# A change to a kernel

A Trainium2 kernel in raw Bass. Each change is traced through the code before it is run; then its result is given, and at the end why.

## The inputs

The reference program's inputs, by name, type and shape:

~~~text
x: float32 [4, 512, 128]
ctx_1024: float32 [4, 32, 128]
mask_SxS2_bk0: bool [512, 32]
g_xattn: float32 [2]
g_ffn: float32 [2]
L0_xattn_Wq: float32 [128, 128]
L0_xattn_Wkv: float32 [128, 256]
L0_ffn_Wr: float32 [8, 128]
L0_ffn_Wqkv: float32 [8, 128, 384]
L0_ffn_Wo: float32 [8, 128, 128]
L1_xattn_Wq: float32 [128, 128]
L1_xattn_Wk: float32 [128, 128]
L1_xattn_Wv: float32 [128, 128]
L1_xattn_Wo: float32 [128, 128]
L1_ffn_ln_gamma: float32 [128]
L1_ffn_ln_beta: float32 [128]
L1_ffn_router_w: float32 [8, 128]
L1_ffn_gate_up_w: float32 [8, 768, 128]
L1_ffn_down_w: float32 [8, 128, 384]
L1_ffn_shared_gate_up_w: float32 [256, 128]
L1_ffn_shared_down_w: float32 [128, 128]
~~~

## The kernel

This version passes the check below. Parts that the changes do not touch are left out, as marked.

~~~python
from contextlib import ExitStack
import numpy as np
import concourse.bass as bass
from concourse import mybir
F32 = mybir.dt.float32
F16 = mybir.dt.float16
BF16 = mybir.dt.bfloat16
I32 = mybir.dt.int32
U32 = mybir.dt.uint32
ALU = mybir.AluOpType
ACT = mybir.ActivationFunctionType
AX = mybir.AxisListType
ds = bass.ds
P = 128
B, S, D = 4, 512, 128
T = S // P
NT = B * T
KC = 32
E = 8
J = S // E
H = 16
HD = D // H
HC = P // KC
NC = H // HC
NROT = 64
FF = 384
FC = FF // P
NF = 2 * FC
WS = 256.0
TP = 2 * P
REG = B * S + TP
TILES = (2 * B * S + E * (TP - 1)) // TP
ROUNDS = -(-TILES // 4)
TTAB = 4 * ROUNDS + 8
PAY_W = D + 3
LN_EPS = 1e-5
TOPV = -3.0e38
NQ = 2 * D + D + 1
W_QK = 0
W_GU = W_QK + E * 2 * D
W_DN = W_GU + E * 2 * FF
W_SG = W_DN + E * FC * D
W_SD = W_SG + 2 * D
W_END = W_SD + D
CH = 512
CHUNKS = -(-W_END // CH)
SH = 2
EARLY = 12
AT_ONCE = 3
WLOAD = 4
WRING = 3 * WLOAD
NX = E * B // 2
TAB_BANK = (2, 6, 5, 7)
A_EVERY = 3
A_PE = {"xt": 6, "scores": 8, "et": 10, "mix": 12, "xt2": 21, "logits": 22}
A_ACT = {"norm": 2, "xt_out": 3, "exp": 6, "et_out": 7, "norm2": 15, "xt2_out": 18, "high": 61}
A_DVE = {"stats": -23, "shift": 13, "sum": 13, "add": 18, "logits_out": 41}
A_POOL = {"rstd": -44, "rstd2": 11, "low": 28}
X_EVERY = 3
X_PE = {"project": 0, "turn": 6, "scores": 6.5, "et": 11, "mix": 14}
X_ACT = {"rows": 2, "turn_out": 4.5, "exp": 6, "et_out": 10.5, "high": 15}
X_DVE = {"rotate": 0, "max": 6, "scale": 7, "low": 16}
C_EVERY = 1
C_PE = {"first_key": -5.25, "scatter": -5.2, "keys": -5.1, "xt": 0.5, "scores": 1.6, "et": 3, "pv": 4, "ot": 5.5, "w": 6, "turn": 9.1,
        "logits": 10.5, "rank": 11.4}
C_ACT = {"early_chunk": -4.9, "keys_out": -4.8, "last_key_out": -1.95, "first_norm": -1.9, "chunk": -1.15, "norm": 1.1, "xt_out": 1.8, "exp": 3.2, "e1t": 4.5, "ont": 6.5, "norm2": 8,
         "high": 8.6, "turn_out": 10.8, "exp_logits": 11.4}
C_DVE = {"residual": -4.8, "shift": 1.9, "over_sum": 4.4, "add": 6.3, "affine": 7.6, "low": 8.9,
         "shift_logits": 10.4, "route": 10.9, "slots": 12}
C_POOL = {"rstd": -4.6, "early_low": -5.3, "low": -0.9, "rstd2": 6.5, "send": 12.5, "send2": 16.1}
C_FIRST = 3
C_ID, C_HM, C_HR, C_S, C_STP, C_EREG, C_I8, C_P8, C_2T = 0, 128, 144, 160, 208, 256, 264, 272, 280
C_END = C_2T + NT
G_ID, G_IOTA, G_TRIG, G_COMB, G_TRI, G_ONE = 0, 128, 192, 704, 832, 960
G_END = 1088
def skewed(n, every, at):
    return [(stage, i) for _, i, stage in sorted((every * i + slot, i, stage) for stage, slot in at.items() for i in range(n))]
def build(nc, x_in, ctx_in, mask_in, gx_in, gf_in, wq0_in, wkv0_in, wr0_in, wv0_in, wo0_in, wk1_in,
          wq1_in, wv1_in, wo1_in, gamma_in, beta_in, router_in, wbig_in, c32_in, c16_in, cbf_in,
          pad_in, out):
    disp = nc.dram_tensor("dispatched_rows", ((E + 1) * REG, PAY_W), F32).ap()
    ytok = nc.dram_tensor("expert_rows", (2 * B * S, D), F32).ap()
# ... lines 83 to 85 left out
    with ExitStack() as ctx:
        def sb(name, shape, dt=F32):
            return ctx.enter_context(nc.sbuf_tensor(name, shape, dt))
        def sem(name):
            return ctx.enter_context(nc.semaphore(name))
        psum = ctx.enter_context(nc.psum_tensor("bank", [P, 8 * 512], F32))
        bank = [psum[:, i * 512:(i + 1) * 512] for i in range(8)]
        x = sb("x", [P, NT, D])
        c32 = sb("c32", [P, C_END])
        c16 = sb("c16", [P, G_END], F16)
        cbf = sb("cbf", [P, 2 * P], BF16)
        ident = c32[:, C_ID:C_ID + P]
        ident16 = c16[:, G_ID:G_ID + P]
        identbf = cbf[:, 0:P]
        causal = cbf[:, P:2 * P]
        tg = sb("tanh_gates", [P, 4])
        graw = sb("graw", [P, 4])
        st = sb("bn_raw", [P, NT, 6])
        mv = sb("mean_var", [P, NT, 2])
        ve = sb("var_eps", [P, NT])
        rstd = sb("rstd", [P, NT])
        nmr = sb("minus_mean_rstd", [P, NT])
        mhalf = sb("minus_half", [P, NT])
        ctxr = sb("ctx_t", [P, B, HC, KC])
        wq0 = sb("wq0", [P, D])
        wkv0 = sb("wkv0", [P, 2 * D])
        wr0 = sb("wr0", [P, E])
        region_w = sb("region_w", [P, 2 * E * D])
        wv0 = region_w[:, 0:E * D].rearrange("p (e d) -> p e d", d=D)
        wo0 = region_w[:, E * D:2 * E * D].rearrange("p (e d) -> p e d", d=D)
        qk = region_w[:, 0:8 * D].rearrange("p (q h d) -> p q h d", q=4, h=2)
        qkt = region_w[:, E * D:E * D + 8 * P].rearrange("p (q n) -> p q n", q=4)
        wk1 = sb("wk1", [P, D])
        wq1 = sb("wq1", [P, D])
        wv1 = sb("wv1", [P, D])
# ... lines 121 to 123 left out
        router = sb("router", [P, E])
        router16 = sb("router16", [P, 2, E], F16)
        mask8 = sb("mask8", [P, T, KC], mybir.dt.uint8)
        maskf = sb("maskf", [P, T, KC])
        maskbf = sb("mask_bias", [P, T, KC], BF16)
        anyk = sb("any_key", [P, T])
        k0t = sb("k0t", [P, B * KC])
        k1t = sb("k1t", [P, B, KC])
        wk0 = sb("wq_k0", [P, B, KC])
        v0 = sb("v0", [KC, B, D])
        vblk = sb("v_blocks", [P, B, H, HD + 1])
        wf = sb("w_scaled", [P, WRING * CH])
        wh = sb("w_high", [P, CHUNKS * CH], F16)
        wl = sb("w_low", [P, CHUNKS * CH], F16)
        vwh = sb("vwo_high", [P, E, D + 1], F16)
        vwl = sb("vwo_low", [P, E, D + 1], F16)
        xh = sb("x_hat", [P, NT, D])
        region_t = sb("region_t", [P, NT * PAY_W])
        xt = region_t[:, 0:B * S].rearrange("p (b s) -> p b s", b=B)
        tab = region_t[:, 0:E * 2 * D].rearrange("p (e h d) -> p e h d", e=E, h=2)
        pay = region_t[:, :].rearrange("p (n w) -> p n w", w=PAY_W)
        es = sb("cross_sub", [P, B, T, KC])
        nm = sb("neg_max", [P, B, T])
        zs = sb("z_sum", [P, B, T])
        rz = sb("r_z", [P, B, T])
        et0 = sb("cross_e_t", [KC, B, S])
        region_s = sb("region_s", [P, 2 * NT * D], F16)
        xs = region_s[:, :].rearrange("p (h n d) -> p h n d", h=2, n=NT)
        yh = region_s[:, 0:E // 2 * B * D].rearrange("p (g b d) -> p g b d", g=E // 2, b=B)
        yl = region_s[:, E // 2 * B * D:E * B * D].rearrange("p (g b d) -> p g b d", g=E // 2, b=B)
        lg = sb("logits0", [P, T, B, E])
        region_k = sb("region_k", [P, 4, S])
        work, sel = (region_k[0:B * E, i, :] for i in range(2))
        selt = sb("chosen_t", [P, P], F16)
        esl, etl = (region_k[:, i, :].rearrange("p (q n) -> p q n", q=4) for i in (1, 2))
        vv = xh
        rpa = region_k[:, 0, 0:4 * D].rearrange("p (q h d) -> p q h d", q=4, h=2)
        top8 = sb("top8", [B * E, 8])
        pos = sb("slot_of_token", [P, T, B, E])
        region_p = sb("region_p", [P, NT * E * J // 2])
        pick = region_p[:, :].bitcast(F16).rearrange("p (n c) -> p n c", n=NT)
        a1 = region_p[:, 0:B * H * KC].rearrange("p (b c) -> p b c", b=B)
        ntt = region_p[:, B * H * KC:2 * B * H * KC].bitcast(F16).rearrange("p (h n) -> p h n", h=2)
        region_q = sb("region_q", [P, NT * E * J // 2])
        pickt = region_q[:, :].bitcast(F16).rearrange("p (n g c) -> p n g c", n=NT, g=E // 2)
        vwf = region_q[:, 0:E * (D + 1)].rearrange("p (e d) -> p e d", e=E)
        yk = region_q[:, :].rearrange("p (n w) -> p n w", n=NT)
        region_x = sb("region_x", [P, 2 * E * B * J], F16)
        xg = region_x[:, :].rearrange("p (h e b j) -> p h e b j", h=2, e=E, b=B)
        trg = sb("trig_gathered", [P, E, B, J], F16)
        rpb = sb("rope_b", [P, 4, 2, NROT])
        lsl = sb("exp_neg_logit", [P, 4])
# ... lines 176 to 179 left out
        kbl = region_p[:, B * H * KC:2 * B * H * KC].rearrange("p (b c) -> p b c", b=B)
        vrep = es[:, :, :, :].rearrange("p b t k -> p b (t k)")
        e1 = region_k[:, 0:2, :]
        e1t = region_k[:, 2:4, :]
        xf = region_x[:, :].bitcast(F32)
        xtc = xf[:, 0:2 * P].rearrange("p (r n) -> p r n", r=2)
        on = xf[:, 2 * P:4 * P].rearrange("p (r n) -> p r n", r=2)
# ... lines 187 to 225 left out
        HB = 2 * FF
# ... lines 227 to 238 left out
        gates_loaded = sem("gates_loaded")
        c16_loaded = sem("c16_loaded")
# ... lines 241 to 248 left out
        k0_out = sem("k0_out")
        v0_out = sem("v0_out")
        wqk0_made = sem("wqk0_made")
        wqk0_out = sem("wqk0_out")
        tanh_done = sem("tanh_done")
        pre0_stats = sem("pre0_stats")
        pre0_rstd = sem("pre0_rstd")
# ... lines 256 to 258 left out
        cross0_scores = sem("cross0_scores")
        cross0_shifted = sem("cross0_shifted")
        cross0_exp = sem("cross0_exp")
        cross0_exp_turned = sem("cross0_exp_turned")
        cross0_exp_out = sem("cross0_exp_out")
        cross0_mixed = sem("cross0_mixed")
        sel_stats = sem("sel_stats")
        sel_rstd = sem("sel_rstd")
        sel_normed = sem("sel_normed")
        sel_turned = sem("sel_turned")
        sel_turned_out = sem("sel_turned_out")
        sel_high = sem("sel_high")
        sel_low = sem("sel_low")
        sel_logits = sem("sel_logits")
        sel_logits_out = sem("sel_logits_out")
        w_high_done = sem("w_high_done")
        w_low_done = sem("w_low_done")
        vwo_made = sem("vwo_made")
        vwo_scaled = sem("vwo_scaled")
        vwo_split = sem("vwo_split")
        logit_rows = sem("logit_rows")
        slot_rows_made = sem("slot_rows_made")
        slot_rows_turned = sem("slot_rows_turned")
        chosen_out = sem("chosen_out")
        slots_counted = sem("slots_counted")
        one_hot_made = sem("one_hot_made")
        gathered = sem("gathered")
# ... lines 286 to 308 left out
        k1_out = sem("k1_out")
# ... lines 310 to 351 left out
        tiles = sem("tiles")
# ... lines 353 to 377 left out
        def wait(eng, s, v):
            if not isinstance(v, int) or v > 0:
                eng.wait_ge(s, v)
        block = ctx.enter_context(nc.Block())
        @block.sync
        def _(eng):
            eng.dma_start(x[:, 0:T, :], x_v[:, 0:T, :]).then_inc(x_loaded[0], 16)
            eng.dma_start(ctxr[:, :, :, :], ctx_in).then_inc(ctx_loaded, 16)
            eng.dma_start(wkv0[:, :], wkv0_in).then_inc(ctx_loaded, 16)
            eng.dma_start(wq0[:, :], wq0_in).then_inc(ctx_loaded, 16)
            for b in range(1, B):
                eng.dma_start(x[:, b * T:(b + 1) * T, :], x_v[:, b * T:(b + 1) * T, :]).then_inc(x_loaded[b], 16)
            eng.dma_start(graw[:, 0:2], gx_in.rearrange("(a n) -> a n", a=1).partition_broadcast(P)).then_inc(gates_loaded, 16)
            eng.dma_start(graw[:, 2:4], gf_in.rearrange("(a n) -> a n", a=1).partition_broadcast(P)).then_inc(gates_loaded, 16)
            eng.dma_start(wr0[:, :], wr0_in).then_inc(gates_loaded, 16)
            eng.dma_start(wv0, wv0_in).then_inc(vo0_loaded, 16)
            eng.dma_start(wo0, wo0_in).then_inc(vo0_loaded, 16)
            eng.dma_start(c16[:, :], c16_in).then_inc(c16_loaded, 16)
            eng.dma_start(cbf[:, :], cbf_in).then_inc(c16_loaded, 16)
            eng.dma_start(wk1[:, :], wk1_in).then_inc(layer1_loaded, 16)
            eng.dma_start(wq1[:, :], wq1_in).then_inc(layer1_loaded, 16)
            eng.dma_start(wv1[:, :], wv1_in).then_inc(layer1_loaded, 16)
# ... lines 400 to 432 left out
            for b in range(B):
                if b < B - 1:
                    eng.wait_ge(sum_done, b + 1)
                else:
                    eng.wait_ge(last_added, 2)
                eng.dma_start(out_v[:, b * T:(b + 1) * T, :], x[:, b * T:(b + 1) * T, :]).then_inc(stored, 16)
            eng.wait_ge(stored, 16 * B)
        @block.scalar
        def _(act):
            act.dma_start(c32[:, :], c32_in).then_inc(c32_loaded, 16)
            nc.scalar.preload_act_table(ACT.Exp)
            act.wait_ge(k0_made, 1)
            act.activation(k0t[:, :], bank[7][:, 0:B * KC], ACT.Copy).then_inc(k0_out, 1)
            act.wait_ge(wqk0_made, 1)
            act.activation(wk0[:, :, :].rearrange("p b k -> p (b k)"), bank[7][:, P:P + B * KC], ACT.Copy).then_inc(wqk0_out, 1)
            act.activation(v0[:, :, :].rearrange("p b k -> p (b k)"), bank[6][0:KC, :], ACT.Copy).then_inc(v0_out, 1)
            act.wait_ge(gates_loaded, 48)
            act.activation(tg[:, :], graw[:, :], ACT.Tanh).then_inc(tanh_done, 1)
            def normalise(b, ready, done):
                act.wait_ge(ready, b + 1)
                for t in range(b * T, (b + 1) * T):
                    last = act.activation(xh[:, t, :], x[:, t, :], ACT.Identity, bias=nmr[:, t:t + 1],
                                          scale=rstd[:, t:t + 1])
                last.then_inc(done, 1)
            def split_high(i):
                if i % WLOAD == 0:
                    act.wait_ge(w_loaded[i // WLOAD], 16)
                n = min(CH, W_END - i * CH)
                r = slice(i % WRING * CH, i % WRING * CH + n)
                act.activation(wf[:, r], wf[:, r], ACT.Copy, scale=WS).then_inc(a_link, 1)
                act.wait_ge(a_link, i + 1)
                act.activation(wh[:, i * CH:i * CH + n], wf[:, r], ACT.Copy).then_inc(w_high_done, 1)
            for stage, b in skewed(B, A_EVERY, A_ACT):
                if stage == "norm":
                    act.wait_ge(x_loaded[b], 16)
                    normalise(b, pre0_rstd, pre0_normed)
                elif stage == "norm2":
                    act.wait_ge(pre0_turned, b + 1)
                    normalise(b, sel_rstd, sel_normed)
                elif stage == "xt_out":
                    act.wait_ge(pre0_turned, b + 1)
                    act.activation(xt[:, b, :], bank[b % 2][:, :], ACT.Copy).then_inc(pre0_turned_out, 1)
                elif stage == "exp":
                    act.wait_ge(cross0_shifted, b + 1)
                    act.activation(es[:, b, :, :], es[:, b, :, :], ACT.Exp, scale=D ** -0.5).then_inc(cross0_exp, 1)
                elif stage == "et_out":
                    act.wait_ge(cross0_exp_turned, b + 1)
                    act.activation(et0[:, b, :], bank[3][0:KC, :], ACT.Copy).then_inc(cross0_exp_out, 1)
                elif stage == "high":
                    act.wait_ge(sel_normed, b + 1)
                    act.activation(xs[:, 0, b * T:(b + 1) * T, :], xh[:, b * T:(b + 1) * T, :], ACT.Copy).then_inc(sel_high, 1)
                elif stage == "xt2_out":
                    act.wait_ge(sel_turned, b + 1)
                    act.activation(xt[:, b, :], bank[b % 2][:, :], ACT.Copy).then_inc(sel_turned_out, 1)
            for i in range(AT_ONCE):
                split_high(i)
            for h in range(2):
                act.wait_ge(vwo_made, h + 1)
                act.activation(vwf[:, 4 * h:4 * h + 4, 0:D], bank[4 + h][:, :].rearrange("p (e d) -> p e d", d=D),
                               ACT.Copy, scale=WS).then_inc(vwo_scaled, 1)
            act.activation(vwf[:, :, D], wr0[:, :], ACT.Copy, scale=WS).then_inc(vwo_scaled, 1)
            act.wait_ge(vwo_scaled, 3)
            act.activation(vwh[:, :, :], vwf[:, :, :], ACT.Copy).then_inc(vwo_scaled, 1)
            act.wait_ge(kv1_made, 1)
            act.activation(k1t[:, :, :].rearrange("p b k -> p (b k)"), bank[2][:, 0:B * KC], ACT.Copy).then_inc(k1_out, 1)
            act.activation(vrep[:, :, :].rearrange("p b k -> p (b k)"), bank[3][:, :], ACT.Copy).then_inc(v1_out, 1)
            for i in range(AT_ONCE, EARLY):
                split_high(i)
            act.wait_ge(vwo_split, 1)
            for b in range(B):
                for t in range(T):
# ... lines 504 to 511 left out
            for q in range(2, 4):
                act.wait_ge(tables_made, q + 1)
                act.activation(tab[:, 2 * q:2 * q + 2, :, :].rearrange("p e h d -> p (e h d)"), bank[TAB_BANK[q]][:, :],
                               ACT.Copy, scale=1.0 / WS).then_inc(tables_out_late, 1)
            for stage, n in skewed(NX, X_EVERY, X_ACT):
                q = n % 4
                if stage == "rows":
# ... lines 519 to 523 left out
                    act.activation(vv[:, q, :], bank[n % 2][:, 2 * D:3 * D], ACT.Copy, scale=1.0 / WS)
                    act.activation(lsl[:, q:q + 1], bank[n % 2][:, 3 * D:3 * D + 1], ACT.Exp, scale=-1.0 / WS).then_inc(rows_out, 1)
                elif stage == "turn_out":
                    act.wait_ge(qk_turned, n + 1)
                    wait(act, slot_scores, n - 3)
                    act.activation(qkt[:, q, :], bank[2 + n % 2][:, 0:2 * P], ACT.Copy, scale=D ** -0.25).then_inc(qk_turned_out, 1)
                elif stage == "exp":
                    act.wait_ge(slot_max, n + 1)
# ... lines 532 to 542 left out
            for stage, t in skewed(NT, C_EVERY, C_ACT):
# ... lines 544 to 550 left out
                elif stage == "first_norm" and t == 0 or stage == "norm" and t % T == 0 and t > 0:
                    act.wait_ge(pre1_rstd, b + 1)
                    for u in range(t, t + T):
                        act.activation(xh[:, u, :], x[:, u, :], ACT.Identity, bias=nmr[:, u:u + 1],
                                       scale=rstd[:, u:u + 1]).then_inc(pre1_normed, 1)
                elif stage == "norm2" and t % T == T - 1:
                    normalise(b, ffn_rstd, ffn_normed)
# ... lines 558 to 565 left out
                elif stage == "exp":
                    act.wait_ge(cross1_shifted, t + 1)
                    act.activation(e1[:, t % 2, :], e1[:, t % 2, :], ACT.Exp, scale=HD ** -0.5).then_inc(cross1_exp, 1)
                elif stage == "xt_out":
                    act.wait_ge(pre1_turned, t + 1)
# ... lines 571 to 580 left out
                elif stage == "exp_logits" and t % T == T - 1:
                    act.wait_ge(route_shifted, b + 1)
                    act.activation(prob[:, b * T:(b + 1) * T, :], prob[:, b * T:(b + 1) * T, :], ACT.Exp,
                                   scale=1.0 / WS).then_inc(route_exp, 1)
            act.wait_ge(top2_difference, 1)
            act.activation(gexp[:, :], gexp[:, :], ACT.Exp).then_inc(top2_exp, 1)
            nc.scalar.preload_act_table(ACT.Silu)
            def shared_act(b0, b1):
                for b in range(b0, b1 + 1):
                    if b > b0:
                        act.wait_ge(sh_hidden, b)
                        act.activation(hsp[:, (b - 1) % 2, 0:S], hs[:, 2 + (b - 1) % 2, :], ACT.Copy).then_inc(sh_high, 1)
                    if b < b1:
                        act.wait_ge(sh_gate_up, 2 * b + 1)
                        wait(act, sh_hidden, b - 1)
                        act.activation(hs[:, b % 2, :], bank[2 * (b % 2)][:, :], ACT.Silu, scale=1.0 / WS).then_inc(sh_silu, 1)
            shared_act(0, SH)
            for s in range(-2, TILES):
# ... lines 599 to 607 left out
                if 0 <= s + 1 < TILES:
                    act.wait_ge(gate_made, s + 2)
                    wait(act, hidden_done, s)
                    act.activation(sil[:, 1 - v, :], gu_ps[1 - v][:, 0:HB], ACT.Silu, scale=1.0 / WS).then_inc(silu_done, 1)
            act.wait_ge(hidden_low, TILES)
            act.wait_ge(down_made, TILES)
# ... lines 614 to 616 left out
            for c in range(2):
                for t in range((B - 1) * T, NT):
                    last = act.activation(yk[:, t, c * D:(c + 1) * D], yk[:, t, c * D:(c + 1) * D], ACT.Copy,
                                          scale=gate[:, t, c:c + 1])
                last.then_inc(last_gated, 1)
        @block.gpsimd
        def _(pool):
            links = [0]
            def link(ins):
                links[0] += 1
                ins.then_inc(g_link, 1)
                pool.wait_ge(g_link, links[0])
            def bcp(ap, n):
                p, a = ap.shape
                return ap.rearrange("p (a o) -> p a o", o=1).to_broadcast((p, a, n))
            link(pool.memset(mhalf[:, :], -0.5))
            def rstd_of(b, ready, done):
                n = slice(b * T, (b + 1) * T)
                pool.wait_ge(ready, b + 1)
                pool.tensor_scalar(nmr[:, n], mv[:, n, 0], -1.0, 0.0, ALU.mult, ALU.add)
                link(pool.tensor_scalar(ve[:, n], mv[:, n, 1], LN_EPS, 1.0, ALU.add, ALU.mult))
                link(pool.tensor_tensor(rstd[:, n], ve[:, n], mhalf[:, n], ALU.pow))
                pool.tensor_tensor(nmr[:, n], nmr[:, n], rstd[:, n], ALU.mult).then_inc(done, 1)
            def split_low(i):
                pool.wait_ge(w_high_done, i + 1)
                n = min(CH, W_END - i * CH)
                r = slice(i % WRING * CH, i % WRING * CH + n)
                c = slice(i * CH, i * CH + n)
                pool.tensor_tensor(wl[:, c], wf[:, r], wh[:, c], ALU.subtract).then_inc(w_low_done, 1)
            for stage, b in skewed(B, A_EVERY, A_POOL):
                n = slice(b * T, (b + 1) * T)
                if stage == "rstd":
                    rstd_of(b, pre0_stats, pre0_rstd)
                elif stage == "rstd2":
                    rstd_of(b, sel_stats, sel_rstd)
                elif stage == "low":
                    pool.wait_ge(sel_high, b + 1)
# ... lines 654 to 657 left out
            for i in range(AT_ONCE):
                split_low(i)
            pool.wait_ge(vwo_scaled, 4)
            pool.tensor_tensor(vwl[:, :, :], vwf[:, :, :], vwh[:, :, :], ALU.subtract).then_inc(vwo_split, 1)
            for i in range(AT_ONCE, EARLY):
                split_low(i)
# ... lines 664 to 674 left out
            pool.wait_ge(one_hot_turned, NT)
            pool.wait_ge(k1_out, 1)
            for b in range(B):
                pool.tensor_tensor(kbl[:, b, :].rearrange("p (h k) -> p h k", k=KC),
                                   k1t[:, b, :].rearrange("p (a k) -> p a k", a=1).to_broadcast((P, H, KC)),
                                   bcp(c32[:, C_HM:C_HM + H], KC), ALU.mult).then_inc(k_blocks_done, 1)
            def send_rows(b, tiles_of_b):
                for t in tiles_of_b:
                    for c in range(2):
                        pool.indirect_dma_start(disp, bass.IndirectOffsetOnAxis(slot[:, b * T + t, c:c + 1].bitcast(U32), 0),
                                                pay[:, b * T + t, :], None).then_inc(sent, 16)
# ... lines 686 to 715 left out
        def _(dve):
            links = [0]
            def link(ins):
                links[0] += 1
                ins.then_inc(v_link, 1)
                dve.wait_ge(v_link, links[0])
            def norm_stats(b, done):
                for t in range(b * T, (b + 1) * T):
                    last = dve.bn_stats(st[:, t, :], x[:, t, :])
                link(last)
                for t in range(b * T, (b + 1) * T):
                    last = dve.bn_aggr(mv[:, t, :], st[:, t, :])
                last.then_inc(done, 1)
            def bc(ap, n):
                p, a = ap.shape
                return ap.rearrange("p (a o) -> p a o", o=1).to_broadcast((p, a, n))
            for stage, b in skewed(B, A_EVERY, A_DVE):
                if stage == "stats":
                    dve.wait_ge(x_loaded[b], 16)
                    norm_stats(b, pre0_stats)
                elif stage == "shift":
                    s3 = bank[2][:, 0:T * KC].rearrange("p (t k) -> p t k", k=KC)
                    dve.wait_ge(cross0_scores, b + 1)
                    link(dve.tensor_reduce(nm[:, b, :], s3, AX.X, ALU.max, negate=True))
                    dve.tensor_tensor(es[:, b, :, :], s3, bc(nm[:, b, :], KC), ALU.add).then_inc(cross0_shifted, 1)
                elif stage == "sum":
                    dve.wait_ge(cross0_exp, b + 1)
                    link(dve.tensor_reduce(zs[:, b, :], es[:, b, :, :], AX.X, ALU.add))
                    link(dve.reciprocal(rz[:, b, :], zs[:, b, :]))
                    if b == 0:
                        dve.wait_ge(tanh_done, 1)
                    link(dve.tensor_scalar(rz[:, b, :], rz[:, b, :], tg[:, 0:1], None, ALU.mult))
                elif stage == "add":
                    dve.wait_ge(cross0_mixed, b + 1)
                    for t in range(T):
                        last = dve.scalar_tensor_tensor(x[:, b * T + t, :], bank[4 + b % 2][:, t * D:(t + 1) * D],
                                                        rz[:, b, t:t + 1], x[:, b * T + t, :], ALU.mult, ALU.add)
                    link(last)
                    norm_stats(b, sel_stats)
                elif stage == "logits_out":
                    dve.wait_ge(sel_logits, b + 1)
                    dve.tensor_copy(lg[:, :, b, :], bank[6][:, 0:T * E].rearrange("p (t e) -> p t e", e=E)).then_inc(sel_logits_out, 1)
            dve.wait_ge(logit_rows, 1)
            for r in range(J // 8):
                src = work if r else bank[0][0:B * E, :]
                link(dve.max(top8[:, :], src))
                link(dve.match_replace(work, top8[:, :], src, TOPV))
            dve.tensor_scalar(sel, work, TOPV, None, ALU.is_equal).then_inc(slot_rows_made, 1)
            dve.wait_ge(slot_rows_turned, 1)
            dve.tensor_copy(selt[:, :], bank[1][:, 0:P]).then_inc(chosen_out, 1)
            dve.wait_ge(slots_counted, 1)
            link(dve.scalar_tensor_tensor(pos[:, :, :, :].rearrange("p t b e -> p (t b e)"), bank[1][:, P:2 * P], 1.0, selt[:, :],
                                          ALU.add, ALU.mult))
            iota = c16[:, G_IOTA:G_IOTA + J].rearrange("p (a j) -> p a j", a=1).to_broadcast((P, E, J))
            dve.wait_ge(c16_loaded, 32)
            for b in range(B):
                for t in range(T):
# ... lines 773 to 780 left out
            for q in range(2):
                dve.wait_ge(tables_made, q + 1)
                dve.tensor_scalar(tab[:, 2 * q:2 * q + 2, :, :].rearrange("p e h d -> p (e h d)"), bank[TAB_BANK[q]][:, :],
                                  1.0 / WS, None, ALU.mult).then_inc(tables_out, 1)
            dve.wait_ge(tables_out, 2)
            half = NROT // 2
# ... lines 787 to 791 left out
                    def table(c0, w):
                        return tab[:, e:e + 1, h, c0:c0 + w].to_broadcast((P, 2, w))
# ... lines 794 to 915 left out
            def over_tiles(v):
                return v.rearrange("p (a e) -> p a e", a=1).to_broadcast((P, TTAB, E))
# ... lines 918 to 952 left out
            def slot_dest(n):
                dve.wait_ge(rows_loaded[n % 4], n // 4 * 16 + 16)
                dve.scalar_tensor_tensor(dst[:, n, :], xd[:, n % 4, :, D + 1], te[:, n:n + 1], xd[:, n % 4, :, D],
                                         ALU.is_equal, ALU.add).then_inc(dest_ready, 1)
            slot_dest(0)
            slot_dest(1)
            for s in range(TILES + 2):
# ... lines 960 to 968 left out
                if 0 <= s - 2:
                    n = s - 2
                    dve.wait_ge(down_made, n + 1)
                    wait(dve, rows_sent[n % 4], n // 4 * 32)
                    dve.tensor_scalar(yv[n % 4], bank[7][:, 0:TP], 1.0 / WS, None, ALU.mult).then_inc(rows_ready, 1)
                if s < TILES:
                    dve.wait_ge(hidden_high, s + 1)
# ... lines 976 to 979 left out
            link(dve.reciprocal(gden[:, :], gden[:, :]))
            dve.tensor_scalar(gate[:, :, 0], gden[:, :], tg[:, 3:4], None, ALU.mult)
            dve.scalar_tensor_tensor(gate[:, :, 1], gexp[:, :], tg[:, 3:4], gden[:, :], ALU.mult, ALU.mult).then_inc(gates_done, 1)
            dve.wait_ge(gates_done, 1)
            shared_dve(SH, B)
# ... lines 985 to 994 left out
        def _(pe):
            def mm(o, l, r, start=True, stop=True):
                return pe.matmul(o, l, r, start=start, stop=stop)
            pe.wait_ge(ctx_loaded, 48)
            ctxt = ctxr[:, :, 0, :]
            mm(bank[7][:, 0:B * KC], wkv0[:, 0:D], ctxt).then_inc(k0_made, 1)
            for b in range(B):
                mm(bank[6][0:KC, b * D:(b + 1) * D], ctxr[:, b, 0, :], wkv0[:, D:2 * D])
            pe.wait_ge(k0_out, 1)
            mm(bank[7][:, P:P + B * KC], wq0[:, :], k0t[:, :]).then_inc(wqk0_made, 1)
            for stage, b in skewed(B, A_EVERY, A_PE):
                n0 = b * T
                if stage == "xt":
                    pe.wait_ge(pre0_normed, b + 1)
                    pe.wait_ge(c32_loaded, 16)
                    if b >= 2:
                        pe.wait_ge(pre0_turned_out, b - 1)
                    for t in range(T):
                        last = pe.transpose(bank[b % 2][:, t * P:(t + 1) * P], xh[:, n0 + t, :], ident)
                    last.then_inc(pre0_turned, 1)
                elif stage == "scores":
                    pe.wait_ge(pre0_turned_out, b + 1)
                    pe.wait_ge(wqk0_out, 1)
                    if b >= 1:
                        pe.wait_ge(cross0_shifted, b)
                    for t in range(T):
                        last = mm(bank[2][:, t * KC:(t + 1) * KC], xt[:, b, t * P:(t + 1) * P], wk0[:, b, :])
                    last.then_inc(cross0_scores, 1)
                elif stage == "et":
                    pe.wait_ge(cross0_exp, b + 1)
                    if b >= 1:
                        pe.wait_ge(cross0_exp_out, b)
                    for t in range(T):
                        last = pe.transpose(bank[3][0:KC, t * P:(t + 1) * P], es[:, b, t, :], ident)
                    last.then_inc(cross0_exp_turned, 1)
                elif stage == "mix":
                    pe.wait_ge(cross0_exp_out, b + 1)
                    pe.wait_ge(v0_out, 1)
                    if b >= 2:
                        pe.wait_ge(sel_stats, b - 1)
                    for t in range(T):
                        last = mm(bank[4 + b % 2][:, t * D:(t + 1) * D], et0[:, b, t * P:(t + 1) * P], v0[:, b, :])
                    last.then_inc(cross0_mixed, 1)
                elif stage == "xt2":
                    pe.wait_ge(sel_normed, b + 1)
                    pe.wait_ge(pre0_turned_out, min(b + 3, B))
                    if b >= 2:
                        pe.wait_ge(sel_turned_out, b - 1)
                    for t in range(T):
                        last = pe.transpose(bank[b % 2][:, t * P:(t + 1) * P], xh[:, n0 + t, :], ident)
                    last.then_inc(sel_turned, 1)
                elif stage == "logits":
                    pe.wait_ge(sel_turned_out, b + 1)
                    pe.wait_ge(gates_loaded, 48)
                    if b >= 1:
                        pe.wait_ge(sel_logits_out, b)
                    for t in range(T):
                        last = mm(bank[6][:, t * E:(t + 1) * E], xt[:, b, t * P:(t + 1) * P], wr0[:, :])
                    last.then_inc(sel_logits, 1)
            pe.wait_ge(sel_logits_out, B)
            for t in range(T):
                last = pe.transpose(bank[0][0:B * E, t * P:(t + 1) * P], lg[:, t, :, :].rearrange("p b e -> p (b e)"), ident)
            last.then_inc(logit_rows, 1)
            pe.wait_ge(vo0_loaded, 32)
            for e in range(E):
                last = mm(bank[4 + e // 4][:, (e % 4) * D:(e % 4 + 1) * D], wv0[:, e, :], wo0[:, e, :])
                if e % 4 == 3:
                    last.then_inc(vwo_made, 1)
            pe.wait_ge(layer1_loaded, 128)
            mm(bank[2][:, 0:B * KC], wk1[:, :], ctxt)
            for b in range(B):
                last = mm(bank[3][:, b * D:(b + 1) * D], ctxr[:, b, :, :].rearrange("p r k -> p (r k)"), wv1[:, :])
            last.then_inc(kv1_made, 1)
            pe.wait_ge(slot_rows_made, 1)
            for t in range(T):
                last = pe.transpose(bank[1][:, t * B * E:(t + 1) * B * E], sel[:, t * P:(t + 1) * P], ident[0:B * E, 0:B * E])
            last.then_inc(slot_rows_turned, 1)
            pe.wait_ge(c16_loaded, 32)
            pe.wait_ge(chosen_out, 1)
            tri, one = c16[:, G_TRI:G_TRI + P], c16[:, G_ONE:G_ONE + P]
            for t in range(T):
                o = bank[1][:, P + t * B * E:P + (t + 1) * B * E]
# ... lines 1077 to 1080 left out
            pe.wait_ge(sel_low, B)
            pe.wait_ge(vwo_scaled, 3)
            pe.wait_ge(v1_out, 1)
            for b in range(B):
# ... lines 1085 to 1112 left out
            for stage, n in skewed(NX, X_EVERY, X_PE):
# ... lines 1114 to 1139 left out
                elif stage == "et":
                    pe.wait_ge(slot_scaled, n + 1)
                    pe.transpose(bank[4 + n % 2][:, P:2 * P], esl[:, q, :], ident).then_inc(slot_exp_turned, 1)
                elif stage == "mix":
                    g = n // 4
# ... lines 1145 to 1154 left out
            for stage, t in skewed(NT, C_EVERY, C_PE):
# ... lines 1156 to 1175 left out
                elif stage == "ot":
                    pe.wait_ge(cross1_over_sum, t + 1)
                    wait(pe, cross1_turned_out, t)
                    pe.transpose(bank[4][:, 0:P], on[:, t % 2, :], ident).then_inc(cross1_turned, 1)
                elif stage == "pv":
                    pe.wait_ge(cross1_exp_out, t + 1)
# ... lines 1182 to 1199 left out
                elif stage == "xt":
                    pe.wait_ge(pre1_normed, t + 1)
                    wait(pe, pre1_turned_out, t)
                    pe.transpose(bank[0][:, 0:P], xh[:, t, :], ident).then_inc(pre1_turned, 1)
                elif stage == "turn" and t % T == T - 1:
                    wait(pe, slots_ready, b)
# ... lines 1206 to 1259 left out
            def load_window(i):
                pe.reg_load(window, te_i[0:1, ds(i, 1)])
            def experts():
                word = pe.snap(window, min_val=0, max_val=8 ** 8 - 1)
                return [(word >> (3 * j)) & (E - 1) for j in range(8)]
            gu_w = [w[:, W_GU:W_DN].rearrange("p (e n) -> p e n", e=E) for w in (wh, wl)]
            dn_w = [w[:, W_DN:W_SG].rearrange("p (e n) -> p e n", e=E) for w in (wh, wl)]
            def turn(n):
                pe.wait_ge(rows_loaded[n % 4], n // 4 * 16 + 16)
                wait(pe, rows_turned_out, n)
                for k in range(2):
                    for h in range(2):
                        w = xd[:, n % 4, h, k * (D // 2):(k + 1) * (D // 2)].bitcast(F16)
                        last = pe.transpose(xt_ps[:, k * TP + h * P:k * TP + (h + 1) * P], w, ident16)
                last.then_inc(rows_turned, 1)
# ... lines 1275 to 1366 left out
    ctxt = a["ctx_1024"].transpose(2, 0, 1)
# ... lines 1368 to 1382 left out
def kernel(**inputs):
    import concourse.bacc as bacc
    from concourse.bass_utils import run_bass_kernel_spmd
    nc = bacc.Bacc("TRN2", target_bir_lowering=False, num_devices=1)
    arrays, args = {}, []
    for n, v in enumerate(laid_out(inputs)):
        v = np.ascontiguousarray(v)
        arrays[f"in{n}"] = v
        args.append(nc.dram_tensor(f"in{n}", v.shape, mybir.dt.from_np(v.dtype), kind="ExternalInput").ap())
    args.append(nc.dram_tensor("out", (B, S, D), F32, kind="ExternalOutput").ap())
    build(nc, *args)
    return run_bass_kernel_spmd(nc, [arrays], core_ids=[0]).results[0]["out"]
~~~

## The check

Each version is built for the chip and then run in the instruction-level simulator with its race detector on. The run must end, and the outputs must be finite and agree with the reference within bounds. A version can fail by a data race, a semaphore race, a deadlock, NaN or inf, wrong values, a read of memory that it has not written, or a refusal by the build. The simulator fills memory that was never written with NaN and refuses most reads of bytes that still belong to an earlier tile.

## Change 1, to the kernel above

~~~diff
--- before.py
+++ after.py
@@ -54,7 +54,7 @@
 A_EVERY = 3
 A_PE = {"xt": 6, "scores": 8, "et": 10, "mix": 12, "xt2": 21, "logits": 22}
 A_ACT = {"norm": 2, "xt_out": 3, "exp": 6, "et_out": 7, "norm2": 15, "xt2_out": 18, "high": 61}
-A_DVE = {"stats": -23, "shift": 13, "sum": 13, "add": 18, "logits_out": 41}
+A_DVE = {"stats": -23, "shift": 13, "sum": 13, "add": 18}
 A_POOL = {"rstd": -44, "rstd2": 11, "low": 28}
 X_EVERY = 3
 X_PE = {"project": 0, "turn": 6, "scores": 6.5, "et": 11, "mix": 14}
@@ -109,7 +109,7 @@
         ctxr = sb("ctx_t", [P, B, HC, KC])
         wq0 = sb("wq0", [P, D])
         wkv0 = sb("wkv0", [P, 2 * D])
-        wr0 = sb("wr0", [P, E])
+        wr0 = sb("wr0", [P, KC])
         region_w = sb("region_w", [P, 2 * E * D])
         wv0 = region_w[:, 0:E * D].rearrange("p (e d) -> p e d", d=D)
         wo0 = region_w[:, E * D:2 * E * D].rearrange("p (e d) -> p e d", d=D)
@@ -130,7 +130,7 @@
         k0t = sb("k0t", [P, B * KC])
         k1t = sb("k1t", [P, B, KC])
         wk0 = sb("wq_k0", [P, B, KC])
-        v0 = sb("v0", [KC, B, D])
+        v0 = sb("v0", [P, B, D])
         vblk = sb("v_blocks", [P, B, H, HD + 1])
         wf = sb("w_scaled", [P, WRING * CH])
         wh = sb("w_high", [P, CHUNKS * CH], F16)
@@ -146,19 +146,19 @@
         nm = sb("neg_max", [P, B, T])
         zs = sb("z_sum", [P, B, T])
         rz = sb("r_z", [P, B, T])
-        et0 = sb("cross_e_t", [KC, B, S])
+        et0 = sb("cross_e_t", [P, B, P])
         region_s = sb("region_s", [P, 2 * NT * D], F16)
         xs = region_s[:, :].rearrange("p (h n d) -> p h n d", h=2, n=NT)
         yh = region_s[:, 0:E // 2 * B * D].rearrange("p (g b d) -> p g b d", g=E // 2, b=B)
         yl = region_s[:, E // 2 * B * D:E * B * D].rearrange("p (g b d) -> p g b d", g=E // 2, b=B)
-        lg = sb("logits0", [P, T, B, E])
         region_k = sb("region_k", [P, 4, S])
-        work, sel = (region_k[0:B * E, i, :] for i in range(2))
+        work = region_k[:, 0, :]
+        sel = region_k[:, 1, :].bitcast(F16)[:, 0:S]
         selt = sb("chosen_t", [P, P], F16)
         esl, etl = (region_k[:, i, :].rearrange("p (q n) -> p q n", q=4) for i in (1, 2))
         vv = xh
         rpa = region_k[:, 0, 0:4 * D].rearrange("p (q h d) -> p q h d", q=4, h=2)
-        top8 = sb("top8", [B * E, 8])
+        top8 = sb("top8", [P, 8])
         pos = sb("slot_of_token", [P, T, B, E])
         region_p = sb("region_p", [P, NT * E * J // 2])
         pick = region_p[:, :].bitcast(F16).rearrange("p (n c) -> p n c", n=NT)
@@ -270,13 +270,12 @@
         sel_high = sem("sel_high")
         sel_low = sem("sel_low")
         sel_logits = sem("sel_logits")
-        sel_logits_out = sem("sel_logits_out")
+        router_padded = sem("router_padded")
         w_high_done = sem("w_high_done")
         w_low_done = sem("w_low_done")
         vwo_made = sem("vwo_made")
         vwo_scaled = sem("vwo_scaled")
         vwo_split = sem("vwo_split")
-        logit_rows = sem("logit_rows")
         slot_rows_made = sem("slot_rows_made")
         slot_rows_turned = sem("slot_rows_turned")
         chosen_out = sem("chosen_out")
@@ -389,7 +388,7 @@
                 eng.dma_start(x[:, b * T:(b + 1) * T, :], x_v[:, b * T:(b + 1) * T, :]).then_inc(x_loaded[b], 16)
             eng.dma_start(graw[:, 0:2], gx_in.rearrange("(a n) -> a n", a=1).partition_broadcast(P)).then_inc(gates_loaded, 16)
             eng.dma_start(graw[:, 2:4], gf_in.rearrange("(a n) -> a n", a=1).partition_broadcast(P)).then_inc(gates_loaded, 16)
-            eng.dma_start(wr0[:, :], wr0_in).then_inc(gates_loaded, 16)
+            eng.dma_start(wr0[:, 0:E], wr0_in).then_inc(gates_loaded, 16)
             eng.dma_start(wv0, wv0_in).then_inc(vo0_loaded, 16)
             eng.dma_start(wo0, wo0_in).then_inc(vo0_loaded, 16)
             eng.dma_start(c16[:, :], c16_in).then_inc(c16_loaded, 16)
@@ -443,11 +442,6 @@
             nc.scalar.preload_act_table(ACT.Exp)
             act.wait_ge(k0_made, 1)
             act.activation(k0t[:, :], bank[7][:, 0:B * KC], ACT.Copy).then_inc(k0_out, 1)
-            act.wait_ge(wqk0_made, 1)
-            act.activation(wk0[:, :, :].rearrange("p b k -> p (b k)"), bank[7][:, P:P + B * KC], ACT.Copy).then_inc(wqk0_out, 1)
-            act.activation(v0[:, :, :].rearrange("p b k -> p (b k)"), bank[6][0:KC, :], ACT.Copy).then_inc(v0_out, 1)
-            act.wait_ge(gates_loaded, 48)
-            act.activation(tg[:, :], graw[:, :], ACT.Tanh).then_inc(tanh_done, 1)
             def normalise(b, ready, done):
                 act.wait_ge(ready, b + 1)
                 for t in range(b * T, (b + 1) * T):
@@ -466,18 +460,26 @@
                 if stage == "norm":
                     act.wait_ge(x_loaded[b], 16)
                     normalise(b, pre0_rstd, pre0_normed)
+                    if b == 0:
+                        act.wait_ge(wqk0_made, 1)
+                        act.activation(wk0[:, :, :].rearrange("p b k -> p (b k)"), bank[7][:, P:P + B * KC],
+                                       ACT.Copy).then_inc(wqk0_out, 1)
+                        act.activation(v0[:, :, :].rearrange("p b k -> p (b k)"), bank[6][:, :], ACT.Copy).then_inc(v0_out, 1)
                 elif stage == "norm2":
                     act.wait_ge(pre0_turned, b + 1)
                     normalise(b, sel_rstd, sel_normed)
                 elif stage == "xt_out":
                     act.wait_ge(pre0_turned, b + 1)
                     act.activation(xt[:, b, :], bank[b % 2][:, :], ACT.Copy).then_inc(pre0_turned_out, 1)
+                    if b == 0:
+                        act.wait_ge(gates_loaded, 48)
+                        act.activation(tg[:, :], graw[:, :], ACT.Tanh).then_inc(tanh_done, 1)
                 elif stage == "exp":
                     act.wait_ge(cross0_shifted, b + 1)
                     act.activation(es[:, b, :, :], es[:, b, :, :], ACT.Exp, scale=D ** -0.5).then_inc(cross0_exp, 1)
                 elif stage == "et_out":
                     act.wait_ge(cross0_exp_turned, b + 1)
-                    act.activation(et0[:, b, :], bank[3][0:KC, :], ACT.Copy).then_inc(cross0_exp_out, 1)
+                    act.activation(et0[:, b, :], bank[3][:, 0:P], ACT.Copy).then_inc(cross0_exp_out, 1)
                 elif stage == "high":
                     act.wait_ge(sel_normed, b + 1)
                     act.activation(xs[:, 0, b * T:(b + 1) * T, :], xh[:, b * T:(b + 1) * T, :], ACT.Copy).then_inc(sel_high, 1)
@@ -490,11 +492,11 @@
                 act.wait_ge(vwo_made, h + 1)
                 act.activation(vwf[:, 4 * h:4 * h + 4, 0:D], bank[4 + h][:, :].rearrange("p (e d) -> p e d", d=D),
                                ACT.Copy, scale=WS).then_inc(vwo_scaled, 1)
-            act.activation(vwf[:, :, D], wr0[:, :], ACT.Copy, scale=WS).then_inc(vwo_scaled, 1)
+            act.activation(vwf[:, :, D], wr0[:, 0:E], ACT.Copy, scale=WS).then_inc(vwo_scaled, 1)
             act.wait_ge(vwo_scaled, 3)
             act.activation(vwh[:, :, :], vwf[:, :, :], ACT.Copy).then_inc(vwo_scaled, 1)
             act.wait_ge(kv1_made, 1)
-            act.activation(k1t[:, :, :].rearrange("p b k -> p (b k)"), bank[2][:, 0:B * KC], ACT.Copy).then_inc(k1_out, 1)
+            act.activation(k1t[:, :, :].rearrange("p b k -> p (b k)"), bank[7][:, 0:B * KC], ACT.Copy).then_inc(k1_out, 1)
             act.activation(vrep[:, :, :].rearrange("p b k -> p (b k)"), bank[3][:, :], ACT.Copy).then_inc(v1_out, 1)
             for i in range(AT_ONCE, EARLY):
                 split_high(i)
@@ -629,6 +631,7 @@
             def bcp(ap, n):
                 p, a = ap.shape
                 return ap.rearrange("p (a o) -> p a o", o=1).to_broadcast((p, a, n))
+            pool.memset(wr0[:, E:KC], 0.0).then_inc(router_padded, 1)
             link(pool.memset(mhalf[:, :], -0.5))
             def rstd_of(b, ready, done):
                 n = slice(b * T, (b + 1) * T)
@@ -748,16 +751,13 @@
                 elif stage == "add":
                     dve.wait_ge(cross0_mixed, b + 1)
                     for t in range(T):
-                        last = dve.scalar_tensor_tensor(x[:, b * T + t, :], bank[4 + b % 2][:, t * D:(t + 1) * D],
+                        last = dve.scalar_tensor_tensor(x[:, b * T + t, :], bank[4 + t][:, 0:D],
                                                         rz[:, b, t:t + 1], x[:, b * T + t, :], ALU.mult, ALU.add)
                     link(last)
                     norm_stats(b, sel_stats)
-                elif stage == "logits_out":
-                    dve.wait_ge(sel_logits, b + 1)
-                    dve.tensor_copy(lg[:, :, b, :], bank[6][:, 0:T * E].rearrange("p (t e) -> p t e", e=E)).then_inc(sel_logits_out, 1)
-            dve.wait_ge(logit_rows, 1)
+            dve.wait_ge(sel_logits, B)
             for r in range(J // 8):
-                src = work if r else bank[0][0:B * E, :]
+                src = work if r else bank[2][:, :]
                 link(dve.max(top8[:, :], src))
                 link(dve.match_replace(work, top8[:, :], src, TOPV))
             dve.tensor_scalar(sel, work, TOPV, None, ALU.is_equal).then_inc(slot_rows_made, 1)
@@ -999,7 +999,7 @@
             ctxt = ctxr[:, :, 0, :]
             mm(bank[7][:, 0:B * KC], wkv0[:, 0:D], ctxt).then_inc(k0_made, 1)
             for b in range(B):
-                mm(bank[6][0:KC, b * D:(b + 1) * D], ctxr[:, b, 0, :], wkv0[:, D:2 * D])
+                mm(bank[6][:, b * D:(b + 1) * D], ctxr[:, b, :, :].rearrange("p r k -> p (r k)"), wkv0[:, D:2 * D])
             pe.wait_ge(k0_out, 1)
             mm(bank[7][:, P:P + B * KC], wq0[:, :], k0t[:, :]).then_inc(wqk0_made, 1)
             for stage, b in skewed(B, A_EVERY, A_PE):
@@ -1024,16 +1024,16 @@
                     pe.wait_ge(cross0_exp, b + 1)
                     if b >= 1:
                         pe.wait_ge(cross0_exp_out, b)
-                    for t in range(T):
-                        last = pe.transpose(bank[3][0:KC, t * P:(t + 1) * P], es[:, b, t, :], ident)
-                    last.then_inc(cross0_exp_turned, 1)
+                    pe.transpose(bank[3][:, 0:P], es[:, b, :, :].rearrange("p t k -> p (t k)"), ident).then_inc(cross0_exp_turned, 1)
                 elif stage == "mix":
                     pe.wait_ge(cross0_exp_out, b + 1)
                     pe.wait_ge(v0_out, 1)
-                    if b >= 2:
-                        pe.wait_ge(sel_stats, b - 1)
+                    pe.wait_ge(wqk0_out, 1)
+                    if b >= 1:
+                        pe.wait_ge(sel_stats, b)
                     for t in range(T):
-                        last = mm(bank[4 + b % 2][:, t * D:(t + 1) * D], et0[:, b, t * P:(t + 1) * P], v0[:, b, :])
+                        k = slice(t * KC, (t + 1) * KC)
+                        last = mm(bank[4 + t][:, 0:D], et0[k, b, :], v0[k, b, :])
                     last.then_inc(cross0_mixed, 1)
                 elif stage == "xt2":
                     pe.wait_ge(sel_normed, b + 1)
@@ -1046,28 +1046,24 @@
                 elif stage == "logits":
                     pe.wait_ge(sel_turned_out, b + 1)
                     pe.wait_ge(gates_loaded, 48)
-                    if b >= 1:
-                        pe.wait_ge(sel_logits_out, b)
-                    for t in range(T):
-                        last = mm(bank[6][:, t * E:(t + 1) * E], xt[:, b, t * P:(t + 1) * P], wr0[:, :])
-                    last.then_inc(sel_logits, 1)
-            pe.wait_ge(sel_logits_out, B)
-            for t in range(T):
-                last = pe.transpose(bank[0][0:B * E, t * P:(t + 1) * P], lg[:, t, :, :].rearrange("p b e -> p (b e)"), ident)
-            last.then_inc(logit_rows, 1)
+                    pe.wait_ge(router_padded, 1)
+                    pe.wait_ge(cross0_shifted, B)
+                    mm(bank[2][b * KC:(b + 1) * KC, :], wr0[:, :], xt[:, b, :]).then_inc(sel_logits, 1)
             pe.wait_ge(vo0_loaded, 32)
             for e in range(E):
                 last = mm(bank[4 + e // 4][:, (e % 4) * D:(e % 4 + 1) * D], wv0[:, e, :], wo0[:, e, :])
                 if e % 4 == 3:
                     last.then_inc(vwo_made, 1)
             pe.wait_ge(layer1_loaded, 128)
-            mm(bank[2][:, 0:B * KC], wk1[:, :], ctxt)
+            mm(bank[7][:, 0:B * KC], wk1[:, :], ctxt)
             for b in range(B):
                 last = mm(bank[3][:, b * D:(b + 1) * D], ctxr[:, b, :, :].rearrange("p r k -> p (r k)"), wv1[:, :])
             last.then_inc(kv1_made, 1)
+            pe.wait_ge(c16_loaded, 32)
             pe.wait_ge(slot_rows_made, 1)
             for t in range(T):
-                last = pe.transpose(bank[1][:, t * B * E:(t + 1) * B * E], sel[:, t * P:(t + 1) * P], ident[0:B * E, 0:B * E])
+                last = mm(bank[1][:, t * B * E:(t + 1) * B * E], sel[:, t * P:(t + 1) * P],
+                          ident16.rearrange("p (b k) -> p b k", b=B)[:, :, 0:E])
             last.then_inc(slot_rows_turned, 1)
             pe.wait_ge(c16_loaded, 32)
             pe.wait_ge(chosen_out, 1)
~~~

### Trace

1. Hunks in order.
- `A_DVE` loses `logits_out`.
- `wr0` grows to [128,32], `v0` to [128,4,128]; `et0` becomes [128,4,128].
- `lg` is dropped. `work` and `sel` span 128 partitions, `sel` as fp16 over half of `region_k[:,1,:]`; `top8` is [128,8].
- `sel_logits_out` and `logit_rows` go; `router_padded` comes.
- The router DMA fills `wr0[:, 0:E]`.
- ACT: the wk0, v0 copies move behind the first `norm`, tanh behind the first `xt_out`; `et0` is read from `bank[3][:, 0:P]`, k1t from bank 7.
- Pool: a memset of `wr0[:, E:KC]`.
- DVE: `add` reads `bank[4 + t]`; the top-8 loop reads bank 2.
- PE: v0 over 128 rows, one `et` transpose, `mix` in row tiles to banks 4 to 7, logits into bank 2 by quadrant, wk1 into bank 7, the turn of `sel` as an fp16 matmul.

2. Space. `wr0` adds 96 bytes per partition; `et0` falls from 8192 to 2048 bytes, `lg` frees 512. `v0` keeps 2048. The total shrinks.

3. v0. `ctxr[:, b, :, :]` flattened is [128,128] as stationary, so row 32r+k of bank 6 holds value row k, if the four r copies are equal. `laid_out` is partly left out; the unchanged `vrep` matmul uses the same flattened form, and `ctxt` is copy 0. Four writes of 128 columns fill bank 6 exactly. ACT copies after `wqk0_made`, raised by a later PE matmul, and TensorE matmuls complete in order.

4. Does moving ACT's copies block a cycle? ACT: k0t, norm(0), then `wait_ge(wqk0_made, 1)`. PE reaches that matmul after only `ctx_loaded` and `k0_out`. norm(0) needs `x_loaded[0]` and `pre0_rstd`, from DVE stats and Pool, neither needing PE. Tanh needs `gates_loaded` at 48, the total of three DMAs with no waits before them; DVE sum(0) waits `tanh_done`, and ACT issues tanh at slot 3, ahead of exp(0) at 6. No cycle.

5. Now the tighter `mix` wait: `if b >= 1: pe.wait_ge(sel_stats, b)`. PE order is xt0, scores0, xt1, et0, scores1, mix0, xt(2), et1, scores2, mix1, xt(3), et2, scores3, mix2, et3, xt2(0), mix3, logits0.
- mix1 waits for 1, raised by DVE add(0) (slot 18), behind shift1 and sum1 (16). shift1 needs scores1, already issued. sum1 needs exp1, behind xt_out(1), et_out(0) and norm(2) on ACT; their PE parts precede mix1.
- mix2 waits for 2: add(1) at 21 is behind sum2, which needs exp2, behind et_out(1) and norm(3). All fed earlier.
- mix3 waits for 3: add(2) at 24 is behind shift3 and sum3. exp3 follows norm2(0) on ACT (both slot 15, smaller index first), which needs `sel_rstd` 1 from add(0). xt2(0), ahead of mix3, needs that same norm2. It progresses.

6. Do the row tiles of `mix` collide? Each t takes rows 32t to 32t+32 of `et0` and `v0`, both [32,128], starting at 0, 32, 64, 96. The Trainium skill's tensor engine page lists those four starts, and its PSUM page warns that different row tiles must not write one bank at once. Outputs are `bank[4 + t][:, 0:D]`, four banks. Between trips, mix(b) waits for `sel_stats` b, raised after add(b-1) read all four banks. Bank 6's first contents are covered by `v0_out`, bank 7's by `wqk0_out`. The single increment on t=3 is enough, since matmuls complete in issue order.

7. Values of `et`. `es[:, b]` flattens to (t k); its transpose puts key k of tile t on row 32t+k, columns being tokens. `et0[k, b, :]` as stationary gives [token, d], accumulated with value rows 0 to 31. `rz[:, b, t]` matches tile t.

8. Logits. `wr0[:, :]` [128,32] stationary, `xt[:, b, :]` [128,512] moving, output `bank[2][32b:32b+32, :]`: 512 fp32, one full bank in one quadrant. Who writes columns 8 to 31? The Pool memset, with `router_padded`; columns 0 to 7 come from the DMA under `gates_loaded`. Those ranges are disjoint. The PSUM page gives clearing per bank and quadrant, so four starts do not disturb each other, and column tiles may share a bank. Old scores in bank 2 have been read: `wait_ge(cross0_shifted, B)`, and shift3 depends only on work issued before logits0.

9. Top-8. DVE waits `sel_logits` at 4, so all 128 rows are written; rows 32b+8 onward are zeros, finite. Round 0 reads bank 2, rounds 1 to 7 `work`. Padded rows may select arbitrary tokens, so does that leak? The turn multiplies by `ident16` viewed [128,4,32] and cut to 0:E: column (b,e) picks only row 32b+e, and the others add 0 times a finite 0 or 1. Result order is b then e, as `pos` expects. Both operands are fp16, exact for 0 and 1; a 3-D moving operand against a 2-D output already occurs with `ctxt`. `ident16` arrives under the added `c16_loaded` wait.

10. Removed wait `sel_logits_out`: what else did it order? Vwo writes banks 4 and 5, wk1 bank 7. PE's logits(3) waits `sel_turned_out` 4, which comes from xt2(3), `sel_normed` 4, `sel_rstd` 4, `sel_stats` 4, hence after add(3) read banks 4 to 7. The turn into bank 1 follows that same wait, ACT having emptied it.

11. Bank 2 while DVE scans it: wk1 no longer goes there, and PE's next printed work sits behind `slot_rows_made`. Tables write bank 7 behind `v1_out`, issued after the k1t copy on ACT's FIFO queue. Lines 1085 to 1112 are left out, as are possible readers of `lg`; no guess is made.

12. `region_k` now holds `work` over all partitions. Its other printed uses (`rpa`, `esl`, `etl`, `e1`, `e1t`) belong to later phases; the printed early stages write none of it. ACT's read of `wr0[:, 0:E]` follows its own `gates_loaded` wait.

13. Weighing: no fault followed to an end. The riskiest access is `mix` at row tiles of 32, closed against collision by `bank[4 + t]` and against overwriting by `pe.wait_ge(sel_stats, b)`. The remaining doubt is a builder rule on start partition 96 and unseen users of removed names. The forecast is a pass.

Verdict before the run: it passes the check (chance of passing: 77 in 100).

### Result

The version passed the check. It also gave the right result on a Trainium2 chip.

## Why change 1 passed

A near version failed with a data race:

~~~text
PsumBankConflict: PSUM bank conflict (core 0): PE WRITE(bank) and the earlier PE WRITE(bank) both use PSUM bank 4, partitions 0-31, and nothing orders them: the earlier instruction is PE instruction #24 and engine PE is only synchronized with PE instructions through #19. PSUM collision: two Tensor Engine matmuls from different row tiles (stationary operands at SBUF partitions 0 and 32, tiling mode 32x128) write the same PSUM bank quadrant (partitions 0-127 and 0-127) without ordering. The PE array runs different row tiles of one tiling mode concurrently; on trn2 this is NRT error 1004 (PSUM_COLLISION) at 4 or more fp32 columns per matmul and silently wrong sums at 1-2 columns.
[cut]
~~~

From that version to this one (the hunks that bear on the fault; 2 others are left out):

~~~diff
--- before.py
+++ after.py
@@ -752,5 +752,5 @@
                     dve.wait_ge(cross0_mixed, b + 1)
                     for t in range(T):
-                        last = dve.scalar_tensor_tensor(x[:, b * T + t, :], bank[4 + b % 2][:, t * D:(t + 1) * D],
+                        last = dve.scalar_tensor_tensor(x[:, b * T + t, :], bank[4 + t][:, 0:D],
                                                         rz[:, b, t:t + 1], x[:, b * T + t, :], ALU.mult, ALU.add)
                     link(last)
@@ -758,5 +758,5 @@
             dve.wait_ge(sel_logits, B)
             for r in range(J // 8):
-                src = work if r else bank[6][:, :]
+                src = work if r else bank[2][:, :]
                 link(dve.max(top8[:, :], src))
                 link(dve.match_replace(work, top8[:, :], src, TOPV))
@@ -1029,9 +1029,10 @@
                     pe.wait_ge(cross0_exp_out, b + 1)
                     pe.wait_ge(v0_out, 1)
-                    if b >= 2:
-                        pe.wait_ge(sel_stats, b - 1)
+                    pe.wait_ge(wqk0_out, 1)
+                    if b >= 1:
+                        pe.wait_ge(sel_stats, b)
                     for t in range(T):
                         k = slice(t * KC, (t + 1) * KC)
-                        last = mm(bank[4 + b % 2][:, t * D:(t + 1) * D], et0[k, b, :], v0[k, b, :])
+                        last = mm(bank[4 + t][:, 0:D], et0[k, b, :], v0[k, b, :])
                     last.then_inc(cross0_mixed, 1)
                 elif stage == "xt2":
@@ -1047,6 +1048,6 @@
                     pe.wait_ge(gates_loaded, 48)
                     pe.wait_ge(router_padded, 1)
-                    pe.wait_ge(v0_out, 1)
-                    mm(bank[6][b * KC:(b + 1) * KC, :], wr0[:, :], xt[:, b, :]).then_inc(sel_logits, 1)
+                    pe.wait_ge(cross0_shifted, B)
+                    mm(bank[2][b * KC:(b + 1) * KC, :], wr0[:, :], xt[:, b, :]).then_inc(sel_logits, 1)
             pe.wait_ge(vo0_loaded, 32)
             for e in range(E):
~~~

The easiest place to break is `mix`. Its four matmuls take operands `et0[k, b, :]` and `v0[k, b, :]` starting at partitions 0, 32, 64 and 96, so they are four row tiles. The rule, from the tensor engine tiling warning on the Trainium skill's PSUM page and repeated in the message, is that different row tiles of one tiling mode must not write one bank and quadrant unordered. `bank[4 + t][:, 0:D]` gives each tile its own bank.

The near version wrote `bank[4 + b % 2][:, t * D:(t + 1) * D]`: disjoint columns of one bank. The message names bank 4 and stationary operands at partitions 0 and 32, likely t = 0 and t = 1 of an even b. Each matmul writes 128 columns, beyond the message's 4. In the kernel before change 1 that same output line was safe because `et0` and `v0` had only KC = 32 partitions, so every t used the row tile at 0.

Spreading over banks 4 to 7 ends the alternation by b, so the wait becomes `sel_stats` at b, raised after add(b-1) has read all four banks. It also takes bank 6, so the logits and their reader move to bank 2, after `pe.wait_ge(cross0_shifted, B)`.

The trace in hindsight. Step 6 decided it: four starts, four banks, and the wait on `sel_stats` at b. Step 5's PE, ACT and DVE orders recount correctly, and mix1 to mix3 each wait only on work already fed. No step that carries the verdict is false. Step 11 is loose where it puts PE's next printed work behind `slot_rows_made`: the vwo matmuls into banks 4 and 5 and the `wv1` matmuls into bank 3 come before that wait, but none of them touches bank 2. Step 3 leaned on the left-out `laid_out` for the equal copies, and step 11 left lines 1085 to 1112 open; step 9 partly accepted the 3-D moving operand because `ctxt` already has one. The pass, in the simulator and on the chip, settles the start at partition 96 and the unseen users of removed names.

To carry over. When matmuls are spread over 32-partition row tiles of one tiling mode, check that no two tiles write one PSUM bank and quadrant unordered, as by giving each its own bank, and that the reuse wait covers every bank the row tiles now occupy.
